# A change to a kernel

A Trainium2 kernel in raw Bass. Each change is traced through the code before it is run; then its result is given, and at the end why.

## The inputs

From the reference program:

~~~python
kernel_name = 'mk_vit_tower_cls_d1_tok_img1024_r4_2eb281'
~~~

The reference program's inputs, by name, type and shape:

~~~text
x: float32 [16, 3, 256, 256]
cls_tok: float32 [1, 1, 256]
L0_attn_in_proj_w: float32 [768, 256]
L0_attn_in_proj_b: float32 [768]
L0_attn_out_w: float32 [256, 256]
L0_attn_out_b: float32 [256]
L0_ffn_w1: float32 [1024, 256]
L0_ffn_conv_w: float32 [1024, 1, 3]
L0_ffn_conv_b: float32 [1024]
L0_ffn_w2: float32 [256, 1024]
~~~

## The kernel

This version passes the check below. Parts that the changes do not touch are left out, as marked.

~~~python
from contextlib import ExitStack
import concourse.bass as bass
from concourse import mybir
ALU = mybir.AluOpType
ACT = mybir.ActivationFunctionType
AX = mybir.AxisListType.X
F32 = mybir.dt.float32
F16 = mybir.dt.float16
BF16 = mybir.dt.bfloat16
I32 = mybir.dt.int32
I16 = mybir.dt.int16
P = 128
B, CH, H, W = 16, 3, 256, 256
# ... lines 14 to 22 stand in the diff
GROUPS = B // GB
BLK = P // GB
ROWS = H // BLK
ROW9 = ROWS + 1
PAIRS = ROWS // 2
PADW = W + 2
SLOTS = 32
HEADS, HD = 16, 16
HEADS_HALF = HEADS // 2
FF = 1024
FT = FF // P
DT = D // P
# ... lines 35 to 70 left out
class Chain:
# ... lines 72 to 80 left out
    def row(self, f):
        if f == 1:
            self.all()
def tower_kernel(nc, x, cls_tok, w_in, b_qk, b_v, w_out, b_out, w1, conv_w, conv_b, w2, const, out):
# ... lines 85 to 92 left out
    with ExitStack() as ctx:
# ... lines 94 to 111 left out
        out9 = sb("out9", [P, ROW9, D])
# ... lines 113 to 115 left out
        w2q = sb("w2q", [P, FT, D], BF16)
# ... lines 117 to 119 left out
        cw = sb("cw", [P, FT, 3])
        cb = sb("cb", [P, FT])
# ... lines 122 to 126 left out
        token = sb("token", [P, 8, ROW9])
# ... lines 128 to 132 left out
        xT = sb("xT", [P, DT, GB, S])
# ... lines 134 to 141 left out
        def arena(name, words):
            mem, used = sb(name, [P, words]), [0]
            def take(n):
# ... lines 145 to 149 left out
            return take, again
        take, again = arena("arena1", 18 * CH * W)
        tmp = [[take(CH * W).rearrange("p (c w) -> p c w", c=CH) for _ in range(6)] for _ in range(2)]
        for f in range(2):
            tmp[f].insert(1, take(CH * W).rearrange("p (c w) -> p c w", c=CH))
        edge = take(4 * CH * W).rearrange("p (r c w) -> p r c w", r=4, c=CH)
# ... lines 156 to 159 left out
        ln = [take(ROW9 * D).rearrange("p (r w) -> p r w", w=D) for _ in range(4)]
        fmax = take(ROW9 * P).rearrange("p (j b r) -> p j b r", j=ROW9, b=GB)
        s2B = fmax
        again()
        ydw_odd = take(FT * S).rearrange("p (t n) -> p t n", t=FT)
        take, again = arena("arena2", FT * ROW9 * P)
        stage, stage2, wwork = take(FT * D), take(FT * D), take(FT * D)
        mag_x, mag_y = [take(2 * CH * W).rearrange("p (f c w) -> p f c w", f=2, c=CH) for _ in range(2)]
        again()
        zs = take(ROW9 * D).rearrange("p (r w) -> p r w", w=D)
        again()
        y8 = take(ROWS * D).rearrange("p (r w) -> p r w", w=D)
        qtokT = take(DT * P).rearrange("p (t n) -> p t n", t=DT)
        qT = take(DT * P).rearrange("p (t n) -> p t n", t=DT)
        onecls = take(P)
        kT = take(2 * DT * S).rearrange("p (f t n) -> p f t n", f=2, t=DT)
        V = take(2 * 2 * D).rearrange("p (f t n) -> p f t n", f=2, t=2)
        qbd = take(DT * HEADS_HALF * SLOTS).rearrange("p (t h q) -> p t h q", t=DT, q=SLOTS)
        attn = take(4 * S).rearrange("p (g n) -> p g n", g=4)
        attnT = take(2 * 2 * 2 * P).rearrange("p (f t n) -> p f t n", f=2, t=2)
        attnT2 = take(2 * 2 * P).rearrange("p (f n) -> p f n", f=2)
        share = take(D).rearrange("p (g d) -> p g d", g=4)
        ctxm = take(D)
        ctxT = take(DT * P).rearrange("p (t n) -> p t n", t=DT)
        osel = qtokT.rearrange("p t n -> p (t n)")
        sm = take(4 * 4).rearrange("p (k g) -> p k g", k=4)
        again()
        f4 = take(FT * ROW9 * P).rearrange("p (t j b r) -> p t j b r", t=FT, j=ROW9, b=GB)
# ... lines 188 to 243 left out
        diagonals = sem("diagonals")
        conv_psum = sem("conv_psum"); conv_taken = sem("conv_taken")
# ... lines 246 to 281 left out
        zi_ready = sem("zi_ready"); zs_ready = sem("zs_ready"); zT_psum = sem("zT_psum"); zT_taken = sem("zT_taken")
# ... lines 283 to 302 left out
        def _(sp):
# ... lines 304 to 317 left out
            sp.dma_start(stage2.rearrange("p (t n) -> p t n", t=FT),
# ... lines 319 to 354 left out
            def store(g):
                sp.wait_ge(out_ready, g + 1)
                for b in range(GB):
                    sp.dma_start(out[bass.ds(g * GB + b, 1), 1:S, :].rearrange("o (p r) d -> (o p) r d", r=ROWS),
                                 out9[b * BLK:(b + 1) * BLK, 0:ROWS, :]).then_inc(out_done, 16)
                sp.dma_start(out[bass.ds(g * GB, GB), 0, :], out9[0:P:BLK, ROWS, :]).then_inc(out_done, 16)
# ... lines 361 to 367 left out
        def _(pool):
# ... lines 369 to 393 left out
            for g in range(GROUPS):
                for row in range(ROWS):
                    if g == 0 and row >= ROWS - 2:
                        row_done()
                        continue
                    if g > 0 and row % 2 == 0 and row < ROWS - 2:
                        carried_gy(g, row // 2 + 1)
                    pool.wait_ge(hypots, g * ROWS + row + 1)
                    for c in range(CH - 1):
                        n += 1
                        pool.dma_start(h9[:, row, :], others[:, row % 2, c, :], accum_op=ALU.add).then_inc(row_sums, 16)
# ... lines 405 to 407 left out
        def _(dve):
            v = nc.vector
            settled = [0]
            def settle():
                settled[0] += 1
                v.memset(idle[:, settled[0]:settled[0] + 1], 0.0)
# ... lines 414 to 421 left out
            def ordered_sum(step, rows, src, width, o, ready=None):
# ... lines 423 to 434 left out
                if ready is None:
# ... lines 436 to 438 left out
            def exact_root(step, val, o, n_root, ready=None):
# ... lines 440 to 454 left out
                if ready is None:
# ... lines 456 to 458 left out
            def rows_of(rows):
                return [a[:, 0:rows, :] for a in ln]
# ... lines 461 to 473 left out
            def norm_rows(step, rows, n_root, before_y=None):
# ... lines 475 to 495 left out
                if before_y is not None:
# ... lines 497 to 502 left out
            def px(row, w):
                return img[:, :, bass.ds(row, 1), w:w + W].rearrange("p c o w -> p c (o w)")
            def edge_row(o, row):
                return stt(o, px(row, 1), 2.0, px(row, 0), ALU.mult, ALU.add)
            def negative_edge_row(o, row):
                return stt(o, px(row, 1), -2.0, px(row, 0), ALU.mult, ALU.subtract)
            def hypotenuse(u, n2, i, slot, gx, gy):
                F = range(2)
                slot(0)
                for f in F:
                    mx = tmp[f][2]
                    dve.wait_ge(mags, n2 + f + 1)
# ... lines 515 to 518 left out
                for f in F:
                    mx, mn, mh = tmp[f][2:5]
                    dve.wait_ge(maxima, n2 + f + 1)
# ... lines 522 to 526 left out
                for f in F:
                    a, b, mx, mn, mh, ml, t = tmp[f]
                    dve.wait_ge(recips, n2 + f + 1)
                    u(tt(b, mx, t, ALU.mult))
                for f in F:
                    nt, b, mx, mn, mh, ml, t = tmp[f]
                    u(stt(nt, b, -2.0, t, ALU.add, ALU.mult))
                for f in F:
                    nt, q, mx, mn = tmp[f][0:4]
                    u.row(f)
                    stt(short(q), mn, -GRID, nt, ALU.mult, ALU.mult).then_inc(quot, 1)
                slot(2)
                for f in F:
                    nt, q, mx, mn, mh, ml, t = tmp[f]
                    dve.wait_ge(quot, n2 + f + 1)
                    u(stt(t, short(q), 1.0 / GRID, mh, ALU.mult, ALU.mult))
                for f in F:
                    nt, q, mx, mn, mh, ml, t = tmp[f]
                    u(tt(t, mn, t, ALU.subtract))
                for f in F:
                    nt, q, mx, mn, mh, ml, t = tmp[f]
                    u(stt(ml, short(q), 1.0 / GRID, ml, ALU.mult, ALU.mult))
                for f in F:
                    nt, q, mx, mn, mh, ml, t = tmp[f]
                    u(tt(t, t, ml, ALU.subtract))
                for f in F:
                    nt, q, mx, mn, mh, ml, t = tmp[f]
                    u(tt(t, t, nt, ALU.mult))
                for f in F:
                    nt, q, mx, r, mh, ml, t = tmp[f]
                    u.row(f)
                    stt(r, t, -GRID, short(q), ALU.mult, ALU.add).then_inc(ratio, 1)
                slot(3)
                for f in F:
                    nl, q, mx, r, hsq, qr, t = tmp[f]
                    dve.wait_ge(ratio, n2 + f + 1)
# ... lines 563 to 570 left out
                for f in F:
                    nl, q, mx, r, hsq, qr, t = tmp[f]
                    dve.wait_ge(hisq, n2 + f + 1)
                    u.row(f)
                    stt(hsq, hsq, GRID * GRID, t, ALU.add, ALU.subtract).then_inc(arg, 1)
                slot(5)
                for f in F:
                    y0, b = tmp[f][3:5]
                    dve.wait_ge(halfrecip, n2 + f + 1)
                    dve.wait_ge(rows_done, n2 + f + 1)
                    stt(sh16[:, f], b, 2.0, y0, ALU.mult, ALU.mult).then_inc(root16, 1)
                slot(6)
                for f in F:
                    rsq, b = tmp[f][0], tmp[f][4]
                    dve.wait_ge(root16sq, n2 + f + 1)
                    u(tt(rsq, b, rsq, ALU.subtract))
                for f in F:
                    rsq, b, mx, y0, x1 = tmp[f][0:5]
                    u.row(f)
                    stt(short(x1), rsq, STEP, y0, ALU.mult, ALU.mult).then_inc(rstep, 1)
                for f in F:
                    rsq, b, mx, y0, x1, xsq, t = tmp[f]
                    dve.wait_ge(rstep, n2 + f + 1)
# ... lines 594 to 601 left out
                for f in F:
                    rsq, xsq = tmp[f][0], tmp[f][5]
                    dve.wait_ge(rstepsq, n2 + f + 1)
# ... lines 605 to 615 left out
                for f in F:
                    rsq, b, mx = tmp[f][0:3]
                    u.row(f)
                    stt(others[:, f], rsq[:, 1:CH, :], 1.0 / GRID, mx[:, 1:CH, :], ALU.mult, ALU.mult).then_inc(hypots, 1)
                dve.wait_ge(hypots, n2 + 2)
            def magnitude_rows(g, i, slot):
                n2 = (g * PAIRS + i) * 2
                steps = U_STEPS if i == 0 else CARRIED_STEPS
                u = Chain(dve, vstep_u, (g - 1) * (U_STEPS + (PAIRS - 1) * CARRIED_STEPS) +
                          (U_STEPS + (i - 1) * CARRIED_STEPS if i else 0), lag=1)
                F = range(2)
                def with_carry(k):
                    if k == 5 and i < PAIRS - 1:
                        for f in F:
                            edge_row(tmp[f][1], 2 * i + f + 4).then_inc(carried, 1)
                    slot(k)
                if i == 0:
                    for f in F:
                        u(negative_edge_row(edge[:, 2 + f], f + 2))
                    for f in F:
                        gy = tmp[f][1]
                        u(tt(gy, px(f, 2), edge[:, 2 + f], ALU.add))
                    for f in F:
                        gy = tmp[f][1]
                        u(tt(gy, gy, edge[:, f], ALU.subtract))
                    for f in F:
                        gy = tmp[f][1]
                        u.row(f)
                        tt(gy, gy, px(f + 2, 2), ALU.subtract).then_inc(gy_ready, 1)
                slot(-2)
                for f in F:
                    u(stt(tmp[f][0], px(2 * i + f + 1, 2), 2.0, px(2 * i + f, 0), ALU.mult, ALU.subtract))
                for f in F:
                    u(stt(tmp[f][2], px(2 * i + f + 1, 0), -2.0, px(2 * i + f, 2), ALU.mult, ALU.add))
                slot(-1)
                for f in F:
                    u(tt(tmp[f][2], tmp[f][2], px(2 * i + f + 2, 0), ALU.subtract))
                for f in F:
                    u(tt(tmp[f][0], tmp[f][0], tmp[f][2], ALU.add))
                for f in F:
                    u.row(f)
                    tt(tmp[f][0], tmp[f][0], px(2 * i + f + 2, 2), ALU.add).then_inc(gx_ready, 1)
                hypotenuse(u, n2, i, with_carry, [t[0] for t in tmp], [t[1] for t in tmp])
                u.all()
                settle()
                assert u.n == steps, u.n
# ... lines 662 to 694 left out
            def first_group(u):
                first_gradients(u)
                for i in range(PAIRS):
# ... lines 698 to 708 left out
                    hypotenuse(u, 2 * i, i, feed, gx, gy)
                dve.wait_ge(hypots, ROWS)
                for c in range(CH - 1):
                    for row in range(ROWS - 2, ROWS):
                        u(tt(h9[:, row, :], h9[:, row, :], others[:, row % 2, c, :], ALU.add))
                u.all()
            def ffn_tiles(w, gf, j, k):
                conv, scale = TILE_SLOTS[k - 1] if k > 0 else (), TILE_SLOTS[k]
                nt = (gf * GB + 2 * j) * FT
                for tap in (0, 2):
                    for i in conv:
                        t = i % FT
                        yd, gp = (ydw, ydw_odd)[i // FT][:, t, :], gpad[:, i % 4, tap:tap + S]
                        if tap == 0:
                            dve.wait_ge(mid_ready, 2 * j * FT + i + 1)
# ... lines 724 to 726 left out
                        else:
                            if t == FT - 1:
                                w.all()
                            ins = stt(yd, gp, cw[:, t, tap:tap + 1], yd, ALU.mult, ALU.add)
                            if t == FT - 1:
# ... lines 732 to 734 left out
                for i in scale:
                    if conv and i % 4 == conv[-1] % 4:
                        w.all()
                    dve.wait_ge(g_psum, nt + i + 1)
                    v.tensor_copy(gpad[:, i % 4, 1:S + 1], (A0, A1, B0, B1)[i % 4][:, 0:S]).then_inc(gd_ready, 1)
            def hidden_maxima(gf, b):
                dve.wait_ge(f_ready, gf * GB + b + 1)
# ... lines 742 to 744 left out
            def ffn_quantize(step, gf, batches, meanwhile_1, meanwhile_2):
                am, sc, dq = small2[:, 0, :], small2[:, 1, :], small2[:, 2, :]
                for b in batches:
                    ins = hidden_maxima(gf, b)
                ins.then_inc(fmax_ready, 1)
                meanwhile_1()
                for k in range(3):
                    dve.wait_ge(fmaxT_psum, gf * 3 + k + 1)
# ... lines 753 to 756 left out
                dve.wait_ge(fmaxT_taken, gf * 3 + 3)
# ... lines 758 to 763 left out
                dve.wait_ge(row2_taken, gf * 3 + 3)
                f3 = f4.rearrange("p t j b r -> p t (j b r)")
                for t in range(FT):
                    if t > 1:
                        dve.wait_ge(fi_ready, gf * FT + t - 1)
                    tt(fi_tile(t), f3[:, t, :], s2B.rearrange("p j b r -> p (j b r)"), ALU.mult).then_inc(fi_ready, 1)
            def ffn_result(step, gf):
                dq = small2[:, 2, :]
                for k in range(5):
                    dve.wait_ge(o_psum, gf * 5 + k + 1)
                    r0, r1 = 2 * k, min(2 * k + 2, ROW9)
                    for r in range(r0, r1):
                        ins = stt(out9[:, r, :], (A0, A1, C0, C1, B0)[k][:, (r - r0) * D:(r - r0 + 1) * D],
                                  dq[:, r:r + 1], out9[:, r, :], ALU.mult, ALU.add)
                    ins.then_inc(o_taken, 1)
                dve.wait_ge(o_taken, gf * 5 + 5)
                v.memset(small[:, 15, 0:1], 0.0).then_inc(out_ready, 1)
                dve.wait_ge(out_ready, gf + 1)
                settle()
            def select(step, g):
# ... lines 784 to 787 left out
                for k in range(4):
                    settle()
                    step(v.max(best[:, k, :], src))
                    if k < 3:
                        settle()
# ... lines 793 to 828 left out
            def shares(step, g, b):
                nb = g * GB + b
                dve.wait_ge(exps, nb * 4 + 4)
                step(v.reciprocal(sm[:, 3, :], sm[:, 2, :]))
                step(tt(share, same_head.unsqueeze(1).to_broadcast([P, 4, 4 * HD]), bc(sm[:, 3, :], 4 * HD), ALU.mult))
            def own_heads(step, g, b):
                dve.wait_ge(ctx_psum, g * GB + b + 1)
                tt(ctxm, B1[:, 0:D], share.rearrange("p g d -> p (g d)"), ALU.mult).then_inc(ctxm_ready, 1)
            def context(step, g, b):
# ... lines 838 to 848 stand in the diff
                v.tensor_scalar(nmean, total, -1.0 / D, None, ALU.mult).then_inc(mean2, 1)
                step(v.tensor_reduce(top, out9[:, :, :], AX, ALU.max))
                step(v.tensor_reduce(low, out9[:, :, :], AX, ALU.min))
                dve.wait_ge(mean2, g + 1)
                step(tt(top, top, nmean, ALU.add))
                step(tt(low, low, nmean, ALU.add))
                step(stt(am, low, -1.0, top, ALU.mult, ALU.max))
                dve.wait_ge(root2, g + 1)
                step(v.reciprocal(rstd, rms))
                step(tt(am, am, rstd, ALU.mult))
                step(v.tensor_scalar(am, am, 1e-5, None, ALU.max))
                step(v.reciprocal(sc, am))
                step(stt(sc, sc, 127.0, rstd, ALU.mult, ALU.mult))
                step(v.tensor_scalar(dq, am, alpha[:, 0:1], None, ALU.mult))
                for row in range(ROW9):
                    ins = v.tensor_scalar(zi[:, row, :], out9[:, row, :], nmean[:, row:row + 1], sc[:, row:row + 1],
                                          ALU.add, ALU.mult)
                ins.then_inc(zi_ready, 1)
# ... lines 867 to 869 left out
            def first_rows(step, g):
# ... lines 871 to 873 left out
                settle()
            def slots_0(step, g):
                def slot(k):
                    if k == -2:
                        select(step, g)
                    if k == -1:
                        slots_to_onehots(step, g)
                    if k == 0: selected_tokens(step, g)
                    if k == 1: queries(step, g, 0)
                    if k == 2: score_maxima(step, g, 0)
                    if k == 3:
                        shares(step, g, 0)
                        queries(step, g, 1)
                    if k == 5: score_maxima(step, g, 1)
                    if k == 6: own_heads(step, g, 0)
                    if k == 7:
                        context(step, g, 0)
                        shares(step, g, 1)
                        queries(step, g, 2)
                    if k == 8: dve.wait_ge(h_saved, g + 1)
                return slot
            def slots_1(step, g):
                def slot(k):
                    if k == -2: score_maxima(step, g, 2)
                    if k == -1: own_heads(step, g, 1)
                    if k == 0:
                        context(step, g, 1)
                        shares(step, g, 2)
                        queries(step, g, 3)
                    if k == 2: score_maxima(step, g, 3)
                    if k == 3: own_heads(step, g, 2)
                    if k == 4:
                        context(step, g, 2)
                        shares(step, g, 3)
# ... lines 908 to 913 stand in the diff
            dve.wait_ge(table_in, 16)
            dve.wait_ge(const_in, 16 * 6)
            for k in range(DT):
                v.tensor_scalar(onehotT[:, k, :], ones, bv_col[:, k:k + 1], None, ALU.mult).then_inc(bv_ready, 1)
            for k in range(2):
                dve.wait_ge(wsum, k + 1)
                step(v.tensor_scalar(alpha[:, k:k + 1], (C0, C1)[k][:, 0:1], 1.0 / (FF * D), 1e-5, ALU.mult, ALU.max))
            v.reciprocal(wscale[:, :], alpha[:, :]).then_inc(wscale_ready, 1)
            step(v.tensor_scalar(alpha[:, :], alpha[:, :], 1.0 / 127.0, None, ALU.mult))
# ... lines 923 to 930 left out
            step(tt(bo_row[:, :], B0[:, 0:D], bo_row[:, :], ALU.add))
            v.tensor_scalar(bo_row[:, :], bo_row[:, :], col(K_KEEP), None, ALU.mult).then_inc(bo_ready, 1)
            dve.wait_ge(bo_ready, 1)
            settle()
            assert norm_step.n == NORM_STEPS - 1, norm_step.n
            with dve.Fori(1, GROUPS) as g:
                gl = g - 1
                norm_step = Chain(dve, vnorm, g * NORM_STEPS - 1)
                step = Chain(dve, vstep, gl * G_STEPS)
# ... lines 940 to 949 stand in the diff
                ffn_result(step, gl)
                assert (norm_step.n, step.n) == (NORM_STEPS, G_STEPS), (norm_step.n, step.n)
            gl = GROUPS - 1
            step = Chain(dve, vstep, gl * G_STEPS)
            select(step, gl)
            slots_to_onehots(step, gl)
            selected_tokens(step, gl)
            queries(step, gl, 0)
            score_maxima(step, gl, 0)
            for b in range(GB):
                if b < GB - 1:
                    queries(step, gl, b + 1)
                shares(step, gl, b)
                if b < GB - 1:
                    score_maxima(step, gl, b + 1)
# ... lines 965 to 971 stand in the diff
                for k in range(len(TILE_SLOTS)):
                    ffn_tiles(w, gl, j, k)
                hidden_maxima(gl, 2 * j)
                dve.wait_ge(y_conv, 2 * j + 2)
                settle()
            ffn_quantize(step, gl, range(1, GB, 2), lambda: None, lambda: None)
            ffn_result(step, gl)
        @block.scalar
        def _(act):
            s = nc.scalar
            def norm_squares(src, ready, g, rows):
                before = g * ROWS + (ROW9 - rows)
                for j in range(rows):
                    act.wait_ge(ready, before + j + 1)
                    ins = s.activation(ln[1][:, j, :], src(j), ACT.Square)
                ins.then_inc(squares, 1)
            def hidden_codes(gf):
                for t in range(FT):
                    act.wait_ge(fi_ready, gf * FT + t + 1)
                    s.activation(fq_tile(t), fi_tile(t), ACT.Copy).then_inc(fq_ready, 1)
            def first_root(g, rows):
                act.wait_ge(root_in, g * 2 + 1)
                s.activation(small[:, 2, 0:rows], small[:, 1, 0:rows], ACT.Sqrt).then_inc(root_seed, 1)
            def second_root(g, rows):
# ... lines 996 to 1002 stand in the diff
                    for f in F:
                        b = tmp[f][1]
                        act.wait_ge(gy_ready, g * 2 - 1 + f)
                        s.activation(b, b, ACT.Abs)
                slot(-2)
                slot(-1)
                if i > 0:
                    for f in F:
                        b = tmp[f][1]
                        act.wait_ge(gy_sums[f], g * (48 * (PAIRS - 1)) - 48 * (PAIRS - 1 - i))
                        s.activation(b, b, ACT.Abs)
                for f in F:
                    a = tmp[f][0]
                    act.wait_ge(gx_ready, n2 - 2 * PAIRS + f + 1)
                    s.activation(a, a, ACT.Abs).then_inc(mags, 1)
                def with_carry(k):
                    slot(k)
                    if k == 3 and i < PAIRS - 1:
                        for f in F:
                            s.activation(nrows[:, f], img[:, :, 2 * i + f + 2, 2:2 + W], ACT.Copy, scale=-1.0).then_inc(neg_rows, 1)
                    if k == 6 and i < PAIRS - 2:
# ... lines 1024 to 1037 stand in the diff
                    s.activation(t, t, ACT.Abs_reciprocal_sqrt, bias=col(K_TINY)).then_inc(recips, 1)
                slot(1)
                slot(2)
                for f in F:
                    q, hsq = tmp[f][1], tmp[f][4]
                    act.wait_ge(ratio, n2 + f + 1)
                    s.activation(hsq, short(q), ACT.Square).then_inc(hisq, 1)
                slot(3)
                slot(4)
                for f in F:
                    y0, b = tmp[f][3:5]
                    act.wait_ge(arg, n2 + f + 1)
                    s.activation(y0, b, ACT.Abs_reciprocal_sqrt, scale=4.0).then_inc(halfrecip, 1)
                slot(5)
                for f in F:
                    rsq = tmp[f][0]
                    act.wait_ge(root16, n2 + f + 1)
                    s.activation(rsq, sh16[:, f], ACT.Square).then_inc(root16sq, 1)
                slot(6)
                for f in F:
                    x1, xsq = tmp[f][4:6]
                    act.wait_ge(rstep, n2 + f + 1)
                    s.activation(xsq, short(x1), ACT.Square, scale=1.0 / STEP).then_inc(rstepsq, 1)
                slot(7)
                slot(8)
                slot(9)
# ... lines 1064 to 1076 left out
                    r = 2 * i + f
                    act.wait_ge(hisq, 2 * i)
                    act.wait_ge(stencil_psum, 2 * r - 2)
                    s.activation(mag_y[:, f], stencil_sum(2 * r % 4), ACT.Abs).then_inc(mags_y, 1)
                    act.wait_ge(stencil_psum, 2 * r - 1)
                    s.activation(mag_x[:, f], stencil_sum((2 * r + 1) % 4), ACT.Abs).then_inc(mags, 1)
            def silu(gf, b, half, yd=ydw):
                fb = f4[:, :, :, bass.ds(b, 1), :].rearrange("p t j o r -> p t j (o r)")
                s.activation(fb[:, :, 0:ROWS, :], yd[:, :, 1:S].rearrange("p t (r j) -> p t j r", j=ROWS), ACT.Silu)
# ... lines 1086 to 1112 stand in the diff
            def ffn_tiles(gf, j, k):
                nt = (gf * GB + 2 * j) * FT
                for i in TILE_SLOTS[k]:
                    t = i % FT
                    act.wait_ge(gd_ready, nt + i + 1)
                    s.activation((ydw, ydw_odd)[i // FT][:, t, :], gpad[:, i % 4, 1:S + 1], ACT.Identity,
                                 scale=cw[:, t, 1:2], bias=cb[:, t:t + 1]).then_inc(mid_ready, 1)
                if k in TAIL_SILU:
                    half = TAIL_SILU.index(k)
                    act.wait_ge(y_conv, 2 * j + half + 1)
                    silu(gf, 2 * j + half, half, (ydw, ydw_odd)[half])
            def ffn_scales(gf):
                for k in range(3):
                    nr = (4, 4, 1)[k]
                    act.wait_ge(row2_psum, gf * 3 + k + 1)
# ... lines 1128 to 1135 left out
            def quantize_weights():
                act.wait_ge(wscale_ready, 1)
                for k, raw in enumerate((stage, stage2)):
                    s.activation(raw, raw, ACT.Copy, bias=ROUND, scale=wscale[:, k:k + 1]).then_inc(wrounded, 1)
                for k, (raw, dst) in enumerate(((stage, w1q), (stage2, w2q))):
                    act.wait_ge(wrounded, k + 1)
                    s.activation(dst.rearrange("p t n -> p (t n)"), raw, ACT.Sign, bias=col(K_NROUND)).then_inc(wq_ready, 1)
# ... lines 1143 to 1152 left out
            def queries(g):
                for t in range(DT):
                    act.wait_ge(q_psum, g + 1)
                    s.activation(qT[:, t, :], C1[:, t * P:(t + 1) * P], ACT.Identity,
                                 bias=bin_col[:, t:t + 1]).then_inc(q_taken, 1)
# ... lines 1158 to 1163 left out
            def keys(g, b):
                for t in range(DT):
                    act.wait_ge(k_psum, (g * GB + b) * 2 + t + 1)
                    s.activation(kT[:, b % 2, t, :], (A0, A1)[t][:, 0:S], ACT.Identity,
                                 bias=bin_col[:, DT + t:DT + t + 1]).then_inc(k_taken, 1)
# ... lines 1169 to 1174 left out
            def exponentials(g, b):
                act.wait_ge(score_max, g * GB + b + 1)
                for hg in range(4):
                    s.activation(attn[:, hg, :], (C0, C1, T0, T1)[hg][:, 0:S], ACT.Exp, scale=0.25,
                                 bias=sm[:, 1, hg:hg + 1], accum_out=sm[:, 2, hg:hg + 1]).then_inc(exps, 1)
            def weights_transposed(g, b):
                nb = g * GB + b
                for f in range(2):
                    act.wait_ge(attnT_psum, nb * 3 + f + 1)
                    s.activation(attnT[:, f, :, :], (C0, C1)[f][:, :].rearrange("p (t n) -> p t n", t=2),
                                 ACT.Copy).then_inc(attnT_taken, 1)
                act.wait_ge(attnT_psum, nb * 3 + 3)
                s.activation(attnT2[0:1, :, :].rearrange("p f n -> p (f n)"), B1[0:1, :], ACT.Copy).then_inc(attnT_taken, 1)
# ... lines 1188 to 1208 stand in the diff
                ins.then_inc(zs_ready, 1)
                for i in range(4):
                    t, k = i // 2, i % 2
                    act.wait_ge(zT_psum, g * 5 + i + 1)
                    s.activation(zT[:, t, :, 1:S].rearrange("p b (r j) -> p j b r", j=ROWS)[:, 4 * k:4 * k + 4],
                                 (T0, T1, B0, B1)[i][:, :].rearrange("p (j b r) -> p j b r", j=4, b=GB),
                                 ACT.Copy).then_inc(zT_taken, 1)
                act.wait_ge(zT_psum, g * 5 + 5)
                for t in range(DT):
                    ins = s.activation(zT[:, t, :, 0:1], A0[:, t * P:(t + 1) * P:BLK].unsqueeze(2), ACT.Copy)
                ins.then_inc(zT_taken, 1)
            def slots_0(g):
                def slot(k):
                    if k == -2:
                        keys(g, 0)
                        values(g, 0)
                    if k == 0: queries(g)
                    if k == 2: exponentials(g, 0)
                    if k == 3:
                        keys(g, 1)
                        values(g, 1)
                    if k == 4: weights_transposed(g, 0)
                    if k == 5: exponentials(g, 1)
                    if k == 6: save_tokens(g)
                    if k == 7:
                        keys(g, 2)
                        values(g, 2)
                    if k == 8: weights_transposed(g, 1)
                return slot
            def slots_1(g):
                def slot(k):
                    if k == -2: exponentials(g, 2)
                    if k == 0:
                        keys(g, 3)
                        values(g, 3)
# ... lines 1244 to 1249 stand in the diff
                    load_rows(act, 0, b, lo, hi_, landed)
            act.wait_ge(table_in, 16)
            for k, out_ in ((-1.0, nident), (-2.0, n2ident)):
                s.activation(out_, ident, ACT.Copy, scale=k).then_inc(negated, 1)
            for i in range(PAIRS):
                if i == 0:
                    first_magnitudes()
                else:
                    magnitudes(i)
                hypotenuse(2 * i, lambda k: weight_means() if i == PAIRS - 1 and k == 4 else None)
            act.wait_ge(const_in, 16 * 6)
            quantize_weights()
            norm_squares(lambda j: ln[0][:, j, :], d_ready, 0, ROW9)
            first_root(0, ROW9)
            second_root(0, ROW9)
            for t in range(DT):
                act.wait_ge(clsT_psum, t + 1)
                s.activation(clsT[:, t:t + 1], (A0, A1)[t][:, 0:1], ACT.Copy).then_inc(clsT_taken, 1)
            tokens_transposed(0)
            with act.Fori(1, GROUPS) as g:
# ... lines 1270 to 1279 stand in the diff
                hidden_codes(gl)
                second_root(g, ROWS)
                tokens_transposed(g)
            gl = GROUPS - 1
            keys(gl, 0)
            values(gl, 0)
            queries(gl)
            for b in range(GB):
                exponentials(gl, b)
                if b == 0:
                    save_tokens(gl)
                if b < GB - 1:
# ... lines 1292 to 1298 stand in the diff
            ffn_scales(gl)
            hidden_codes(gl)
        @block.tensor
        def _(pe):
            mm = nc.tensor.matmul
            tr = nc.tensor.transpose
            def px(row, w, a, b):
                return img[:, a:b, row, w:w + W]
            def stencil(r):
# ... lines 1308 to 1348 left out
            pe.wait_ge(weights_in, 32)
            pe.wait_ge(clsT_taken, DT)
            for k in range(DT):
                ins = mm(C0[0:1, 0:D], clsT[:, k:k + 1], win[:, k, 2 * D:3 * D], start=(k == 0), stop=(k == DT - 1))
            ins.then_inc(vcls_psum, 1)
            pe.wait_ge(bv_ready, DT)
            for k in range(DT):
                ins = mm(B0[:, 0:D], onehotT[:, k, :], wout[:, k, :], start=(k == 0), stop=(k == DT - 1))
            ins.then_inc(bo_psum, 1)
# ... lines 1358 to 1363 stand in the diff
                    for k in range(3):
                        ins = mm((C0, C1, T0, T1)[i % 4][:, 0:S], diagonal(t, k), gpad[:, i % 4, k:k + S],
# ... lines 1366 to 1373 stand in the diff
                        i = b * FT + t
                        if i >= 4:
                            pe.wait_ge(gd_ready, g * (GB * FT) + i - 3)
                        for k in range(DT):
                            ins = mm((A0, A1, B0, B1)[i % 4][:, 0:S], w1q[:, k, t * P:(t + 1) * P], zT[:, k, b, :],
                                     start=(k == 0), stop=(k == DT - 1))
                        ins.then_inc(g_psum, 1)
                        if convolve and i >= 3:
                            convolution(i - 3)
                if convolve:
                    for i in range(GB * FT - 3, GB * FT):
# ... lines 1385 to 1392 left out
                pe.wait_ge(gd_ready, (g + 1) * (GB * FT))
# ... lines 1394 to 1399 left out
                for t in range(FT):
                    pe.wait_ge(fq_ready, g * FT + t + 1)
                    for k in range(5):
                        first, last = 2 * k, min(2 * k + 1, ROWS)
                        for r in range(first, last + 1):
                            ins = mm((A0, A1, C0, C1, B0)[k][:, (r % 2) * D:(r % 2 + 1) * D],
                                     fq_tile(t)[:, r * P:(r + 1) * P], w2q[:, t, :],
                                     start=(t == 0 and r == first), stop=(t == FT - 1 and r == last))
                        if t == FT - 1:
                            ins.then_inc(o_psum, 1)
            def transposed(g, result_taken=None):
                pe.wait_ge(e_ready, g + 1)
                pe.wait_ge(clsT_taken, 2)
                for i in range(4):
# ... lines 1414 to 1416 left out
                    if i == 3 and result_taken is not None:
# ... lines 1418 to 1441 left out
            def attention(g):
# ... lines 1443 to 1517 left out
                for k in range(5):
                    for r in range(2 * k, min(2 * k + 2, ROW9)):
                        mm((B0, C0, C1, T0, T1)[k][:, (r % 2) * D:(r % 2 + 1) * D], ident, out9[:, r, :],
# ... lines 1521 to 1532 left out
                for i in range(4):
                    t, k = i // 2, i % 2
                    for j in range(4):
                        ins = tr((T0, T1, B0, B1)[i][:, j * P:(j + 1) * P], zs[:, 4 * k + j, t * P:(t + 1) * P], ident)
                    ins.then_inc(zT_psum, 1)
                for t in range(DT):
                    ins = tr(A0[:, t * P:(t + 1) * P], zs[:, ROWS, t * P:(t + 1) * P], ident)
                ins.then_inc(zT_psum, 1)
            transposed(0)
            pe.wait_ge(bo_ready, 1)
            with pe.Fori(1, GROUPS) as g:
                attention(g - 1)
                feed_forward(g - 1, convolve=True)
                transposed(g, g * 5)
            attention(GROUPS - 1)
            feed_forward(GROUPS - 1, convolve=False)
# ... lines 1549 to 1554 left out
def kernel(x, cls_tok, L0_attn_in_proj_w, L0_attn_in_proj_b, L0_attn_out_w, L0_attn_out_b,
# ... lines 1556 to 1567 left out
    arrays = {
# ... lines 1569 to 1576 left out
        "conv_w": np.ascontiguousarray(np.asarray(L0_ffn_conv_w).reshape(FT, P, 3).transpose(1, 0, 2)),
        "conv_b": lay(np.asarray(L0_ffn_conv_b).reshape(FT, P), t=True),
# ... lines 1579 to 1585 left out
~~~

## The check

Each version is built for the chip and then run in the instruction-level simulator with its race detector on. The run must end, and the outputs must be finite and agree with the reference within bounds. A version can fail by a data race, a semaphore race, a deadlock, NaN or inf, wrong values, a read of memory that it has not written, or a refusal by the build. The simulator fills memory that was never written with NaN and refuses most reads of bytes that still belong to an earlier tile.

## Change 1, to the kernel above

~~~diff
--- before.py
+++ after.py
@@ -14,9 +14,13 @@
 D = 256
 S = H + 1
 TOPK = 27
-SCALE_SLOTS = ((), (), (0, 1), (2, 3), (4, 5, 6), (7,), (8,), (), (9, 10), (11, 12, 13), (14, 15), ())
-TAKE_SLOTS = ((), (), (), (0, 1), (2, 3), (4, 5, 6), (7,), (), (8,), (9, 10), (11, 12, 13), (14, 15))
-SILU_SLOTS = (6, 9)
+FFN_SLOTS = (
+    {2: ((0, 1, 2, 3), None, ()), 3: ((4, 5), None, (0, 1)), 4: ((6,), None, (2, 3)), 5: ((7,), None, (4, 5)),
+     6: ((8, 9), None, (6, 7)), 7: ((10, 11), 0, (8, 9)), 8: ((12, 13), None, (10, 11)), 9: ((14, 15), None, (12, 13))},
+    {-2: ((), None, (14, 15)), -1: ((), 1, ()),
+     0: ((16, 17), None, ()), 1: ((18, 19), None, (16, 17)), 2: ((20, 21, 22), None, (18, 19)),
+     3: ((23,), None, (20, 21, 22)), 4: ((24,), None, (23,)), 6: ((25, 26), 2, (24,)),
+     7: ((27, 28, 29), None, (25, 26)), 8: ((30, 31), None, (27, 28, 29)), 9: ((), None, (30, 31))})
 TILE_SLOTS = tuple((2 * k, 2 * k + 1) for k in range(8)) + ((),)
 TAIL_SILU = (5, 8)
 GB = 4
@@ -838,11 +842,12 @@
                 dve.wait_ge(pick_psum, g * GB + b + 1)
                 v.tensor_copy(ctxT[:, :, b * SLOTS:(b + 1) * SLOTS],
                               B1[:, D:D + DT * SLOTS].rearrange("p (t q) -> p t q", t=DT)).then_inc(ctxT_ready, 1)
-            def attend(step, g):
+            def output_offsets(step, g):
                 dve.wait_ge(osel_psum, g + 1)
                 step(stt(osel, A0[:, 0:D], col(K_KEEP), bo_row[:, :], ALU.mult, ALU.add))
                 dve.wait_ge(mean_psum, g + 1)
                 stt(osel, A1[:, 0:D], 1.0 / S, osel, ALU.mult, ALU.add).then_inc(osel_ready, 1)
+            def token_codes(step, g):
                 total, nmean, sq, rms, rstd, am, sc, dq = (token[:, k, :] for k in range(8))
                 top, low = token2[:, 0, :], token2[:, 1, :]
                 dve.wait_ge(sum2, g + 1)
@@ -908,6 +913,13 @@
                     if k == 7: own_heads(step, g, 3)
                     if k == 8: context(step, g, 3)
                 return slot
+            def slots_2(step, g):
+                def slot(k):
+                    if k == -1: output_offsets(step, g)
+                    if k == 1:
+                        token_codes(step, g)
+                        settle()
+                return slot
             norm_step = Chain(dve, vnorm)
             first_group(Chain(dve, vstep_g0, lag=1))
             step = Chain(dve, vstep0)
@@ -940,10 +952,8 @@
                 first_rows(norm_step, g)
                 magnitude_rows(g, 0, slots_0(step, gl))
                 magnitude_rows(g, 1, slots_1(step, gl))
-                attend(step, gl)
-                settle()
-                for j in range(2):
-                    magnitude_rows(g, 2 + j, lambda k: None)
+                magnitude_rows(g, 2, slots_2(step, gl))
+                magnitude_rows(g, 3, lambda k: None)
                 ffn_quantize(step, gl, range(GB), lambda: norm_mean(norm_step, ROWS, g),
                              lambda: norm_variance(norm_step, ROWS, g * 2 + 1))
                 norm_tokens(norm_step, g, ROWS, lambda: dve.wait_ge(o_psum, gl * 5 + 5))
@@ -965,7 +975,8 @@
                 own_heads(step, gl, b)
                 context(step, gl, b)
             dve.wait_ge(h_saved, gl + 1)
-            attend(step, gl)
+            output_offsets(step, gl)
+            token_codes(step, gl)
             settle()
             with dve.Fori(0, 2) as j:
                 w = Chain(dve, vtiles, j * TILE_STEPS, lag=1)
@@ -996,7 +1007,7 @@
                 norm_squares(y_row, y_ready, g, rows)
                 act.wait_ge(root_in, g * 2 + 2)
                 s.activation(e9[:, 0:rows], small[:, 6, 0:rows], ACT.Sqrt).then_inc(root_seed, 1)
-            def magnitude_rows(g, i, slot):
+            def magnitude_rows(g, i, slot, before_root=None):
                 n2 = (g * PAIRS + i) * 2
                 F = range(2)
                 if i == 0:
@@ -1024,14 +1035,16 @@
                         for f in F:
                             act.wait_ge(carried, g * (2 * (PAIRS - 1)) - 2 * (PAIRS - 1 - i) + f + 1)
                             s.activation(edge[:, (2 * i + f) % 4], tmp[f][1], ACT.Copy, scale=-1.0).then_inc(neg_edges, 1)
-                hypotenuse(n2, with_carry)
-            def hypotenuse(n2, slot):
+                hypotenuse(n2, with_carry, before_root)
+            def hypotenuse(n2, slot, before_root=None):
                 F = range(2)
                 slot(0)
                 for f in F:
                     mx, t = tmp[f][2], tmp[f][6]
                     act.wait_ge(maxima, n2 + f + 1)
                     s.activation(t, mx, ACT.Square).then_inc(maxsq, 1)
+                if before_root is not None:
+                    before_root()
                 for f in F:
                     t = tmp[f][6]
                     act.wait_ge(maxsq, n2 + f + 1)
@@ -1086,27 +1099,23 @@
                 s.activation(fb[:, :, ROWS, :], yd[:, :, 0:1].to_broadcast([P, FT, BLK]), ACT.Silu).then_inc(f_ready, 1)
                 act.wait_ge(f_ready, gf * GB + b + 1)
                 s.activation(idle[:, half:half + 1], clsT[:, 0:1], ACT.Copy)
-            def ffn_take(gf, j, k):
-                nt = (gf * GB + 2 * j) * FT
-                for i in SCALE_SLOTS[k + 2]:
+            def ffn_take(gf, scale, image, take):
+                nt = gf * (GB * FT)
+                for i in scale:
                     if i >= 4:
                         act.wait_ge(conv_psum, nt + i - 3)
                     act.wait_ge(g_psum, nt + i + 1)
                     s.activation(gpad[:, i % 4, 1:S + 1], (A0, A1, B0, B1)[i % 4][:, 0:S], ACT.Copy).then_inc(gd_ready, 1)
-                if SILU_SLOTS[0] == k:
-                    act.wait_ge(conv_taken, nt + FT)
-                    silu(gf, 2 * j, 0)
-                for i in TAKE_SLOTS[k + 2]:
+                if image is not None:
+                    act.wait_ge(conv_taken, nt + (image + 1) * FT)
+                    silu(gf, image, image % 2)
+                for i in take:
                     t = i % FT
                     act.wait_ge(conv_psum, nt + i + 1)
                     s.activation(ydw[:, t, :], (C0, C1, T0, T1)[i % 4][:, 0:S], ACT.Identity,
                                  bias=cb[:, t:t + 1]).then_inc(conv_taken, 1)
-                if SILU_SLOTS[1] == k:
-                    act.wait_ge(conv_taken, nt + 2 * FT)
-                    silu(gf, 2 * j + 1, 1)
-            def tap_diagonals(g):
-                act.wait_ge(zT_psum, g * 5 + 5)
-                for t in range(FT):
+            def tap_diagonals(tiles):
+                for t in tiles:
                     for k in range(3):
                         ins = s.activation(diagonal(t, k), ident, ACT.Identity, scale=cw[:, t, k:k + 1])
                 ins.then_inc(diagonals, 1)
@@ -1188,21 +1197,24 @@
             def save_tokens(g):
                 act.wait_ge(slot9_in, g * 32 + 32)
                 s.activation(out9[:, :, :], h9[:, :, :], ACT.Copy).then_inc(h_saved, 1)
-            def attend(g):
-                total, nmean, sq, rms = (token[:, k, :] for k in range(4))
+            def residual_sums(g):
+                total = token[:, 0, :]
                 for k in range(5):
                     act.wait_ge(res_psum, g * 5 + k + 1)
                     for row in range(2 * k, min(2 * k + 2, ROW9)):
                         ins = s.activation(out9[:, row, :], (B0, C0, C1, T0, T1)[k][:, (row % 2) * D:(row % 2 + 1) * D],
                                            ACT.Copy, accum_out=total[:, row:row + 1])
                 ins.then_inc(sum2, 1)
+            def residual_squares(g):
+                nmean, sq, rms = (token[:, k, :] for k in range(1, 4))
                 act.wait_ge(mean2, g + 1)
                 for row in range(ROW9):
-                    ins = s.activation(ln[2][:, row, :], out9[:, row, :], ACT.Square, bias=nmean[:, row:row + 1],
+                    ins = s.activation(zs[:, row, :], out9[:, row, :], ACT.Square, bias=nmean[:, row:row + 1],
                                        accum_out=sq[:, row:row + 1])
                 ins.then_inc(squares2, 1)
                 act.wait_ge(squares2, g + 1)
                 s.activation(rms, sq, ACT.Sqrt, scale=1.0 / D, bias=col(K_EPS)).then_inc(root2, 1)
+            def tokens_scaled(g):
                 act.wait_ge(zi_ready, g + 1)
                 for row in range(ROW9):
                     ins = s.activation(zs[:, row, :], zi[:, row, :], ACT.Copy, scale=token[:, 7, row:row + 1])
@@ -1244,6 +1256,21 @@
                     if k == 1: weights_transposed(g, 2)
                     if k == 2: exponentials(g, 3)
                     if k == 3: weights_transposed(g, 3)
+                    if k == 8: tap_diagonals(range(4))
+                return slot
+            def slots_2(g):
+                def slot(k):
+                    if k == 0: residual_sums(g)
+                    if k == 1:
+                        tokens_scaled(g)
+                        tap_diagonals(range(4, FT))
+                    if k in FFN_SLOTS[0]:
+                        ffn_take(g, *FFN_SLOTS[0][k])
+                return slot
+            def slots_3(g):
+                def slot(k):
+                    if k in FFN_SLOTS[1]:
+                        ffn_take(g, *FFN_SLOTS[1][k])
                 return slot
             for lo, hi_, landed in ((0, 3, img_first), (3, 4, img_second)):
                 for b in range(1, GB, 2):
@@ -1270,10 +1297,9 @@
                 gl = g - 1
                 magnitude_rows(g, 0, slots_0(gl))
                 magnitude_rows(g, 1, slots_1(gl))
-                attend(gl)
-                tap_diagonals(gl)
-                for j in range(2):
-                    magnitude_rows(g, 2 + j, lambda k: ffn_take(gl, j, k))
+                magnitude_rows(g, 2, slots_2(gl), lambda: residual_squares(gl))
+                magnitude_rows(g, 3, slots_3(gl))
+                silu(gl, GB - 1, 1)
                 norm_squares(lambda j: ln[0][:, j, :], d_ready, g, ROWS)
                 ffn_scales(gl)
                 first_root(g, ROWS)
@@ -1292,7 +1318,9 @@
                     keys(gl, b + 1)
                     values(gl, b + 1)
                 weights_transposed(gl, b)
-            attend(gl)
+            residual_sums(gl)
+            residual_squares(gl)
+            tokens_scaled(gl)
             with act.Fori(0, 2) as j:
                 for k in range(len(TILE_SLOTS)):
                     ffn_tiles(gl, j, k)
@@ -1358,6 +1386,8 @@
             def feed_forward(g, convolve):
                 def convolution(i):
                     nt, t = g * (GB * FT), i % FT
+                    if i == 0 or i == 4:
+                        pe.wait_ge(diagonals, 2 * g + 1 + i // 4)
                     pe.wait_ge(gd_ready, nt + i + 1)
                     if i >= 4:
                         pe.wait_ge(conv_taken, nt + i - 3)
@@ -1366,8 +1396,6 @@
                                  start=(k == 0), stop=(k == 2))
                     ins.then_inc(conv_psum, 1)
                 pe.wait_ge(wq_ready, 2)
-                if convolve:
-                    pe.wait_ge(diagonals, g + 1)
                 pe.wait_ge(zT_taken, g * 5 + 5)
                 for b in range(GB):
                     for t in range(FT):
~~~

### Trace

1. Hunks in order.
 - Constants: `FFN_SLOTS` replaces `SCALE_SLOTS`, `TAKE_SLOTS`, `SILU_SLOTS`; tile indices run 0..31.
 - DVE: `attend` becomes `output_offsets` (`osel`, `osel_ready`) and `token_codes` (`token`, `token2`, `zi`).
 - DVE `slots_2`: these run at slots -1 and 1 of pair 2; the loop and the tail are rewritten to match.
 - ACT: `before_root` runs between the `maxsq` squares and the roots.
 - ACT `ffn_take`: tile lists and an image number; semaphores `g_psum`, `gd_ready`, `conv_psum`, `conv_taken`, buffers `gpad`, `ydw`. `tap_diagonals` takes a tile range and loses its `zT_psum` wait.
 - ACT `attend` becomes `residual_sums`, `residual_squares`, `tokens_scaled`; the squares' scratch moves from `ln[2]` to `zs`.
 - ACT slots: `tap_diagonals(range(4))` in pair 1, the rest in pair 2, FFN work in pairs 2 and 3, then a bare `silu(gl, GB - 1, 1)`.
 - PE: waits on `diagonals` at conv 0 and conv 4.

2. Can the new scratch harm a live tile? Sizes: ROWS = 8, ROW9 = 9, D = 256. `zs` is words 0..2303 of arena2. `y8` is 0..2047 and `qtokT`, hence `osel`, is 2048..2303. So `zs[:, 8, :]` lies exactly on `osel`. The square is issued after `act.wait_ge(mean2, g + 1)`; DVE raises `mean2` after `sum2`, and `sum2` follows `act.wait_ge(res_psum, g * 5 + k + 1)` for k = 0..4, the residual matmuls that consume `osel`. The overlap is ordered. The second write of `zs`, in `tokens_scaled`, comes after `act.wait_ge(squares2, g + 1)`, so write-after-write is covered too. The old `ln[2]`, words 4608..6911 of arena1, would lie on the second half of `tmp`, live in pair 2; the move is needed.

3. Do the mid-pair waits form a cycle? DVE slot -1 gives `osel_ready`; PE gives `res_psum`; ACT slot 0 runs `residual_sums` and raises `sum2`. ACT then needs `maxima`, which DVE produces from `mags`; ACT raised `mags` before its slot 0. DVE's slot 1 sits in the left-out lines between `slot(0)` and the `recips` wait, and its exact place is not printed. If it follows the `maxima` increments, `token_codes` meets `sum2`, raises `mean2`, and waits `root2`; ACT's `before_root` supplies that without waiting for `recips`. ACT's slot 1 waits `zi_ready` after raising `recips`. No cycle appears in the printed order. Where `zi` lives is left out.

4. The diagonals count: ACT raises `diagonals` once per call, two per group. PE waits `2 * g + 1 + i // 4`: for g = 0, values 1 and 2; for g = 1, 3 and 4; for g = 2, 5 and 6. These match. A left multiplication by a register occurs already in `2 * j * FT`. Could tiles 0..3 overwrite diagonals still read by the previous group? ACT waited for `conv_psum` of tile 31 of that group before its `take`, so those reads ended. Whether `diagonal(t, k)` shares memory with something attention uses is not printed, so the lost `zT_psum` wait stays open for tiles 0..3; tiles 4..7 follow it inside `tokens_scaled`.

5. FFN ring by hand. PE: g(i) needs `gd_ready` of i-3; conv(i) follows g(i+3), needs `gd_ready` i+1 and `conv_taken` i-3.
 - First: slot 2 of pair 2 scales 0..3, needing only g(0..3). Slot 3 scales 4 and 5: `conv_psum` 1 and 2, meaning conv(0) after g(3) and conv(1) after g(4); both can run. Takes 0 and 1 follow.
 - Slot 5: scale 7, take 4 and 5. conv(5) follows g(8), which needs `gd_ready` 5; 8 are given.
 - Slot 7: scales 10, 11; then image 0 waits `conv_taken` 8, given by takes 0..7 in slots 3 to 6. Take 8 then overwrites `ydw[:, 0]` after silu's own `f_ready` wait.
 - Middle: pair 3 slot 2 scales 20, 21, 22. Scale 22 needs conv(18), which follows g(21) with `gd_ready` 18 and `conv_taken` 15; 16 are taken by then. Slot 3 take 22 needs conv(22) after g(25), `gd_ready` 22, with 24 given; its `conv_taken` 19 is met by takes 0..19.
 - Last: slot 7 scale 29 needs conv(25), `gd_ready` 26, given. Slot 8 scale 31 needs conv(27), `conv_taken` 24, and 27 are taken. Takes 30 and 31 come in slot 9, after conv(31).
 Each tile 0..31 appears once in each list, and no wait is out of reach.

6. How does each silu know that `ydw` is complete? Images 0, 1 and 2 go through `act.wait_ge(conv_taken, nt + (image + 1) * FT)`: values 8, 16, 24. Image 3 does not appear in `FFN_SLOTS`. It is the bare line `silu(gl, GB - 1, 1)` after `magnitude_rows(g, 3, slots_3(gl))`. The removed code had `act.wait_ge(conv_taken, nt + 2 * FT)` in front of `silu(gf, 2 * j + 1, 1)`; for j = 1 that is the count of 32 takes. The new call has no such wait.

7. Is that read ordered some other way? Take 31 issues `s.activation(ydw[:, t, :], ...).then_inc(conv_taken, 1)` with t = 7 in slot 9, the last `slot` call printed in `hypotenuse`. The first line of `silu` reads `yd[:, :, 1:S]` over all eight tiles; its only wait, `f_ready`, comes after both its reads. The waits in slot 9 are `conv_psum` nt + 31 and nt + 32. PE's tail convolutions, 30 and 31, need `conv_taken` only up to 27 and 28, so even transitively these prove takes 0..27 complete. Takes 28..31, tiles t = 4..7, are unproved at silu. Lines 1064 to 1076 are left out; they follow the last slot and lead into `magnitudes`, and nothing printed suggests a `conv_taken` wait among them.

8. Does ACT's queue order close it? The Trainium skill's VectorE page states that a same-engine read-after-write is not safe by the pipeline flush, and reports stale data also for a ScalarE accumulator output used by the next op; the ScalarE FIFO is an issue order. The kernel itself puts a wait on its own increments between several such pairs printed, as in `act.wait_ge(maxsq, n2 + f + 1)` and `act.wait_ge(wrounded, k + 1)`. Take 31 and the silu are back to back, with no instruction between in the printed code. So the write and the read of `ydw` are unordered.

9. Remaining places. The tail calls `residual_sums`, `residual_squares`, `tokens_scaled` in the old order. `f4` written by silu over `zs` follows `zT_taken` through g and conv. Next group's take 0 on `ydw` follows silu's `f_ready` wait.

10. Weighing: the slot schedule runs without a cycle and the `zs` reuse is ordered. The certain fault is image 3's silu reading `ydw[:, 4:8]` without any wait on `conv_taken` 32, in the first pass of the group loop. The open point, what the early diagonals share memory with, would also be a race. The forecast is a data race reported on `ydw` between the last takes and the silu.

Verdict before the run: it fails with a data race (chance of passing: 10 in 100).

### Result

The version failed with a data race.

~~~text
RaceCondition: Single-core race (core 0)
READ(xT) without proper synchronization with prior op WRITE(xT) which is Activation instruction #360, but this READ is only synchronized with Activation instructions through #359.
Prior Instruction I-4546 : ACT Activation wait:S[conv_psum]>=R[Activation_tmp_4522] out=[dt.float32@xT_set+1028:[[2056, 128], [1, 257]]] in=[dt.float32@psum_set+2048:[[4096, 128], [1, 257]], dt.float32@cb_set+4:[[8, 128], [1, 1]], 1, 0] func=ActivationFunctionType.Identity  update:S[conv_taken]++1
Current Instruction I-4553 : ACT Activation out=[dt.float32@arena2_set+96:[[9216, 128], [1152, 8], [128, 8], [1, 32]]] in=[dt.float32@xT_set+1:[[2056, 128], [257, 8], [1, 8], [8, 32]], 0, 1, 0] func=ActivationFunctionType.Silu 
~~~

## Trying a fix

Steps 6 to 8 found it. I-4546, Activation #360, writes `xT_set+1028`, tile 4 (4 * 257) of `ydw`: take 28. I-4553, image 3's `Silu` (`arena2_set+96`, 3 * 32), reads all eight tiles, ordered only through #359. The bare call needs the group's full `conv_taken` count first.

~~~diff
--- before.py
+++ after.py
@@ -1300,4 +1300,5 @@
                 magnitude_rows(g, 2, slots_2(gl), lambda: residual_squares(gl))
                 magnitude_rows(g, 3, slots_3(gl))
+                act.wait_ge(conv_taken, g * (GB * FT))
                 silu(gl, GB - 1, 1)
                 norm_squares(lambda j: ln[0][:, j, :], d_ready, g, ROWS)
~~~

With `gl = g - 1`, `g * (GB * FT)` is the old group's base plus 32, so the wait covers takes 28 to 31. All are issued earlier on the same engine and PE has already supplied their `conv_psum`, so no cycle arises. Images 0 to 2 already wait for 8, 16 and 24. The remaining risk is a second fault in later passes, in left-out placements such as `diagonal` or `zi`; the first pass had already run past their first uses. Chance of passing: 86 in 100.

The patched version passed the check.

The pass confirms that a wait for the group's 32 takes is enough for image 3's silu and that no second fault the check can see lay behind it; the patched version was not run on a chip. The patch cures the fault. It restores one removed wait and leaves the order of the new schedule as it is. This silu, and the ACT work queued behind it, now starts only after the last takes complete. The printed code shows no other place to mend.

## Why change 1 failed

A same-engine read needs synchronization with the earlier write. The simulator applies this rule. The Trainium skill's VectorE page states it too, with measurements for VectorE and a ScalarE accumulator output, so harm on a chip from this plain tile read is unclear. Before the change, `act.wait_ge(conv_taken, nt + 2 * FT)` with j = 1 protected this image.

The trace in hindsight. The forecast was right. Steps 6 and 7 decided it: the missing wait on 32 takes, and takes 0..27 proved complete through convolution 31.

Step 5 is false in one count: "16 are taken by then" should be 18, since slot 1 of pair 3 has already issued takes 16 and 17. The 15 that convolution 18 needs is still met, so its conclusion stands. Its "after conv(31)" holds only for take 31; take 30 waits for `conv_psum` nt + 31, that is convolution 30, which leaves the conclusion unchanged.

Step 3 rested on left-out lines for the place of `slot(1)`, and step 4 left open what the early diagonals share memory with. The patched version keeps both and passes, which settles them for the simulator only.

To carry over. When work is moved out of a helper that waits before it, list the waits the helper made and check that the moved call is still ordered after the completion of every write it reads, by a wait on the producer's count, by a chain of waits that proves it, or by an explicit drain. A wait on another engine's count may prove only part of the writes, here 28 of 32.
